# A change to a kernel

A Trainium2 kernel in Tile. Each change is traced through the code before it is run; then its result is given, and at the end why.

## The inputs

From the reference program:

~~~python
kernel_name = 'mk_gps_d1_gnn_r8_cf39e1'
~~~

The reference program's inputs, by name, type and shape:

~~~text
x: float32 [12500, 256]
src: int32 [200000]
dst: int32 [200000]
edge_weight: float32 [200000]
L0_gnn_W: float32 [256, 256]
L0_gnn_b: float32 [256]
L0_mix_Wqkv: float32 [1536, 256]
L0_mix_Wout: float32 [256, 512]
L0_mix_bout: float32 [256]
L0_ffn_gate_w: float32 [256, 8]
L0_ffn_gate_b: float32 [8]
L0_ffn_w1: float32 [8, 256, 1024]
L0_ffn_b1: float32 [8, 1024]
L0_ffn_w2: float32 [8, 1024, 256]
L0_ffn_b2: float32 [8, 256]
~~~

## The kernel

This version passes the check below. Parts that the changes do not touch are left out, as marked.

~~~python
from contextlib import ExitStack
import concourse.bass as bass
import concourse.tile as tile
from concourse import mybir
from concourse.bass import ds
from concourse._compat import with_exitstack
F32 = mybir.dt.float32
BF = mybir.dt.bfloat16
I32 = mybir.dt.int32
AF = mybir.ActivationFunctionType
OP = mybir.AluOpType
AX = mybir.AxisListType
PSUM = bass.MemoryType.PSUM
DRAM = bass.MemoryType.DRAM
Off = bass.IndirectOffsetOnAxis
N, D, NE = 12500, 256, 200000
# ... lines 17 to 23 stand in the diff
NS = NB + NB % 2
EB = 125
EC = NE // EB
# ... lines 27 to 37 stand in the diff
FMAX = 3.4028234663852886e38
MAGIC = 12582912.0
@with_exitstack
def gps_layer(ctx: ExitStack, tc: tile.TileContext, x, src, dst, ew, gW, gb, Wqkv, Wout, bout,
              gate_w, gate_b, w1, b1, w2, b2, out):
    nc = tc.nc
    V, S, G, T, SY = nc.vector, nc.scalar, nc.gpsimd, nc.tensor, nc.sync
    ctx.enter_context(tc.manual_schedule())
    cst = ctx.enter_context(tc.tile_pool(name="cst", bufs=1))
    dram = ctx.enter_context(tc.tile_pool(name="dram", bufs=1, space=DRAM))
# ... lines 48 to 54 stand in the diff
    dif = cst.tile([128, 128], I32, name="dif")
    G.iota(dif, pattern=[[1, 128]], base=0, channel_multiplier=-1)
    ident = cst.tile([128, 128], F32, name="ident")
    V.tensor_scalar(ident, dif, 0.0, None, op0=OP.is_equal)
    identb = cst.tile([128, 128], BF, name="identb")
    V.tensor_copy(identb, ident)
    lows = cst.tile([128, 128], BF, name="lows")
    V.tensor_scalar(lows, dif, 0.0, None, op0=OP.is_gt)
    lowi = cst.tile([128, 128], BF, name="lowi")
    V.tensor_scalar(lowi, dif, 0.0, None, op0=OP.is_ge)
    onesb = cst.tile([128, 128], BF, name="onesb")
    V.memset(onesb, 1.0)
    iof = cst.tile([128, 128], F32, name="iof")
    G.iota(iof, pattern=[[1, 128]], base=0, channel_multiplier=0, allow_small_or_imprecise_dtypes=True)
    iob = cst.tile([128, 128], BF, name="iob")
    V.tensor_copy(iob, iof)
    ut_i = cst.tile([128, CT, CT + 1], I32, name="ut_i")
    G.iota(ut_i, pattern=[[-1, CT], [1, CT + 1]], base=0, channel_multiplier=0)
    U = cst.tile([128, CT, CT + 1], BF, name="U")
    V.tensor_scalar(U, ut_i, 0.0, None, op0=OP.is_gt)
    bias = cst.tile([128, D], F32, name="bias")
    bias2 = cst.tile([128, D], F32, name="bias2")
    SY.dma_start(bias, bcast(gb, 128, D))
    SY.dma_start(bias2, bcast(bout, 128, D))
    V.tensor_add(bias, bias, bias2)
    epsc = cst.tile([128, 1], F32, name="epsc")
    V.memset(epsc, EPS)
    Mw = cst.tile([128, 2, D], F32, name="Mw")
    zr = cst.tile([128, 4096], F32, name="zr")
    G.memset(zr, 0.0)
    def zero_lists():
        flat = L_d.rearrange("a b -> (a b)")
        tot = LRR * 2
        per = tot // 128
        v = flat.rearrange("(p q) -> p q", p=128)
        for q in range(0, per, 4096):
            SY.dma_start(v[:, q:min(per, q + 4096)], zr[:, :min(per, q + 4096) - q])
    wp = ctx.enter_context(tc.tile_pool(name="wp", bufs=1))
    WgT = wp.tile([128, 2, D], F32, name="WgT")
    WkvT = wp.tile([128, 2, 2 * H * DH], F32, name="WkvT")
    WoT = wp.tile([128, 4, D], F32, name="WoT")
    Wq = wp.tile([128, 4, D], F32, name="Wq")
    with tc.tile_pool(name="pw", bufs=2) as pw, tc.tile_pool(name="pwp", bufs=2, space=PSUM) as pwp:
        wg = pw.tile([128, 2, D], F32, name="wg")
        SY.dma_start(wg, gW.rearrange("(a p) c -> p a c", p=128))
        SY.dma_start(Wq, Wqkv[0:512].rearrange("(a p) c -> p a c", p=128))
        wo = pw.tile([128, 2, 512], F32, name="wo")
        SY.dma_start(wo, Wout.rearrange("(a p) c -> p a c", p=128))
        cent = pw.tile([128, 128], F32, name="cent")
        V.tensor_copy(cent, ident)
        for h in range(2):
            hs = slice(h * 64, h * 64 + 64)
            V.tensor_scalar(cent[hs, hs], cent[hs, hs], -1.0 / DH, None, op0=OP.add)
        wkv = pw.tile([128, 8, D], F32, name="wkv")
        SY.dma_start(wkv, Wqkv[512:1536].rearrange("(a p) c -> p a c", p=128))
        for a in range(2):
            p = pwp.tile([128, 2, 128], F32, name="p")
            for c in range(2):
                T.transpose(p[:, c, :], wg[:, a, c * 128:(c + 1) * 128], ident)
            S.activation(WgT[:, :, a * 128:(a + 1) * 128], p, AF.Copy)
        for a in range(4):
            p = pwp.tile([128, 2, 128], F32, name="p")
            for c in range(2):
                T.transpose(p[:, c, :], wo[:, c, a * 128:(a + 1) * 128], ident)
            S.activation(WoT[:, a, :], p.rearrange("p a b -> p (a b)"), AF.Copy)
        for a in range(8):
            p = pwp.tile([128, 2, 128], F32, name="p")
            for c in range(2):
                T.matmul(p[:, c, :], wkv[:, a, c * 128:(c + 1) * 128], cent, start=True, stop=True)
            S.activation(WkvT[:, :, a * 128:(a + 1) * 128], p, AF.Copy)
    ecst = ctx.enter_context(ExitStack())
    ep = ecst.enter_context(tc.tile_pool(name="ep", bufs=1))
    key = ep.tile([EB, EC], F32, name="key")
    sbh = ep.tile([EB, EC], BF, name="sbh")
    wv = ep.tile([EB, EC], F32, name="wv")
    SY.dma_start(wv, ew.rearrange("(p c) -> p c", p=EB))
    with tc.tile_pool(name="ep0", bufs=1) as ep0:
        si = ep0.tile([EB, EC], I32, name="si")
        di = ep0.tile([EB, EC], I32, name="di")
        SY.dma_start(si, src.rearrange("(p c) -> p c", p=EB))
        SY.dma_start(di, dst.rearrange("(p c) -> p c", p=EB))
        sf = ep0.tile([EB, EC], F32, name="sf")
        sb = ep0.tile([EB, EC], F32, name="sb")
        V.tensor_copy(sf, si)
        V.tensor_scalar(sb, sf, 1.0 / B, -(B - 1) / (2 * B), op0=OP.mult, op1=OP.add)
        V.tensor_scalar(sb, sb, MAGIC, None, op0=OP.add)
        V.tensor_scalar(sb, sb, MAGIC, None, op0=OP.subtract)
        V.tensor_copy(sbh, sb)
        V.scalar_tensor_tensor(sf, sb, -float(B), sf, op0=OP.mult, op1=OP.add)
# ... lines 144 to 158 stand in the diff
        def sort_one(c):
            cs = slice(c * CT, (c + 1) * CT)
            O[c] = so.tile([EB, CT, NS], BF, name="O", bufs=4)
            V.tensor_tensor(O[c], iob[:EB, None, :NS].to_broadcast([EB, CT, NS]),
                            sbh[:, cs, None].to_broadcast([EB, CT, NS]), op=OP.is_equal)
        def sort_hot(c):
            pf = sps.tile([NS, CT + 1], F32, name="pf", bufs=2)
            for t in range(CT):
                T.matmul(pf, O[c][:, t, :], U[:EB, t, :], start=(t == 0), stop=(t == CT - 1))
            Of[c] = so.tile([EB, CT, NS], F32, name="Of", bufs=5)
            S.activation(Of[c], O[c], AF.Copy)
# ... lines 170 to 176 stand in the diff
            V.tensor_tensor(cnt[:, 1:2], cnt[:, 1:2], pf[:, CT:CT + 1], op=OP.max)
        def sort_count(c):
            cb[c] = so.tile([EB, CT, NS], BF, name="cb")
            for g in range(4):
                pc = sps.tile([EB, 4, NS], F32, name="pc", bufs=2)
                T.matmul(pc, lows[:EB, :EB], O[c][:, 4 * g:4 * g + 4, :], start=True, stop=False)
                for t in range(4):
                    T.matmul(pc[:, t, :], cc[c][:, 4 * g + t:4 * g + t + 1].to_broadcast([NS, EB]),
                             identb[:NS, :NS], start=False, stop=(t == 3))
                S.activation(cb[c][:, 4 * g:4 * g + 4, :], pc, AF.Copy)
        def sort_rank(c):
            cs = slice(c * CT, (c + 1) * CT)
            V.tensor_tensor(cb[c], cb[c], O.pop(c), op=OP.mult)
            f5 = so.tile([EB, CT, NS // 2], BF, name="f5")
            V.tensor_tensor(f5, cb[c][:, :, :NS // 2], cb[c][:, :, NS // 2:], op=OP.add)
            rk = so.tile([EB, CT], BF, name="rk")
            with nc.allow_low_precision("one term of the sum is not zero"):
                V.tensor_reduce(rk, f5, axis=AX.X, op=OP.add)
            R = so.tile([EB, CT, RC], BF, name="R")
            V.tensor_tensor(R, iob[:EB, None, :RC].to_broadcast([EB, CT, RC]),
                            rk[:, :, None].to_broadcast([EB, CT, RC]), op=OP.is_equal)
            Rm[c] = so.tile([EB, CT, RC, 2], F32, name="Rm", bufs=3)
            G.tensor_tensor(Rm[c][:, :, :, 0], R, key[:, cs, None].to_broadcast([EB, CT, RC]), op=OP.mult)
            G.tensor_tensor(Rm[c][:, :, :, 1], R, wv[:, cs, None].to_broadcast([EB, CT, RC]), op=OP.mult)
        def sort_place(c):
            pm = sps.tile([NS, RC, 2], F32, name="pm")
            for t in range(CT):
                T.matmul(pm, Of[c][:, t, :], Rm[c][:, t], start=(t == 0), stop=(t == CT - 1))
            ms = so.tile([NS, RC, 2], F32, name="ms", bufs=3)
# ... lines 206 to 212 stand in the diff
            for i in range(NCH + 5):
                if 0 <= i - 5 < NCH:
                    sort_store(i - 5, ms.pop(i - 5))
                if i < NCH:
                    sort_one(i)
                if 0 <= i - 1 < NCH:
                    sort_sum(i - 1, pf.pop(i - 1))
                    sort_count(i - 1)
                yield
                if 0 <= i - 4 < NCH:
                    ms[i - 4] = sort_place(i - 4)
                if i < NCH:
                    pf[i] = sort_hot(i)
# ... lines 226 to 278 stand in the diff
        V.tensor_scalar(ov[:, 1:2], cnt[:, 1:2], float(RC), None, op0=OP.is_gt)
        po = sps.tile([2, NS], F32, name="pf", bufs=2)
        T.matmul(po, ov, ident[:NS, :NS], start=True, stop=True)
        o1 = so.tile([2, 1], F32, name="o1")
        V.tensor_reduce(o1, po, axis=AX.X, op=OP.max)
        po2 = sps.tile([1, 2], F32, name="pm")
        T.matmul(po2, o1, ident[:2, :2], start=True, stop=True)
        o2 = so.tile([1, 1], F32, name="o2")
        V.tensor_reduce(o2, po2, axis=AX.X, op=OP.max)
        bad = cst.tile([1, 1], I32, name="bad")
        V.tensor_copy(bad, o2)
    ecst.close()
    badv = nc.values_load(bad[0:1, 0:1], min_val=0, max_val=1)
    with tc.If(badv > 0):
        with tc.tile_pool(name="fb", bufs=1) as fb, tc.tile_pool(name="fbp", bufs=1, space=PSUM) as fbp:
            zero_lists()
            with tc.For_i(0, EC) as i:
                s_i = fb.tile([EB, 1], I32, name="s_i")
                d_i = fb.tile([EB, 1], I32, name="d_i")
                w_i = fb.tile([EB, 1], F32, name="w_i")
                for t, a in ((s_i, src), (d_i, dst), (w_i, ew)):
                    SY.dma_start(t, a.rearrange("(c p) -> c p", p=EB)[ds(i, 1), :].rearrange("c p -> p c"))
                m = fb.tile([EB, D], F32, name="m")
                G.indirect_dma_start(out=m, out_offset=None, in_=z_d[:, :], in_offset=Off(ap=d_i[:, :1], axis=0))
                V.tensor_scalar(m, m, w_i, None, op0=OP.mult)
                s_f = fb.tile([EB, 1], F32, name="s_f")
                V.tensor_copy(s_f, s_i)
                pe = fbp.tile([EB, EB], F32, name="pe")
                T.matmul(pe, s_f.to_broadcast([EB, EB]), ident[:EB, :EB], start=True, stop=True)
                eq = fb.tile([EB, EB], F32, name="eq")
                V.tensor_scalar(eq, pe, s_f, None, op0=OP.is_equal)
                pq = fbp.tile([EB, D], F32, name="pq")
                T.matmul(pq, eq, m, start=True, stop=True)
                low = fb.tile([EB, EB], F32, name="low")
                V.tensor_scalar(low, dif[:EB, :EB], 0.0, None, op0=OP.is_lt)
                V.tensor_tensor(low, low, eq, op=OP.mult)
                du = fb.tile([EB, 1], F32, name="du")
                V.tensor_reduce(du, low, axis=AX.X, op=OP.add)
                V.tensor_scalar(du, du, BIG, None, op0=OP.mult)
                w_x = fb.tile([EB, 1], I32, name="w_x")
                V.tensor_tensor(w_x, du, s_f, op=OP.add)
                cur = fb.tile([EB, D], F32, name="cur")
                G.indirect_dma_start(out=cur, out_offset=None, in_=xr_d[:, :], in_offset=Off(ap=s_i[:, :1], axis=0))
                V.tensor_add(cur, cur, pq)
                G.indirect_dma_start(out=xr_d[:, :], out_offset=Off(ap=w_x[:, :1], axis=0), in_=cur, in_offset=None,
                                     bounds_check=N - 1, oob_is_err=False)
    rcst = ctx.enter_context(ExitStack())
    gp = rcst.enter_context(tc.tile_pool(name="gp", bufs=2))
    ap_ = rcst.enter_context(tc.tile_pool(name="ap_", bufs=2))
    rp = rcst.enter_context(tc.tile_pool(name="rp", bufs=2))
    ps = rcst.enter_context(tc.tile_pool(name="ps", bufs=1, space=PSUM))
    gwt = rp.tile([128, 2, E], F32, name="gwt", bufs=1)
    SY.dma_start(gwt, gate_w.rearrange("(a p) e -> p a e", p=128))
    gbt = rp.tile([128, E], F32, name="gbt", bufs=1)
    SY.dma_start(gbt, bcast(gate_b, 128, E))
    rev = rp.tile([128, E], F32, name="rev", bufs=1)
    V.tensor_scalar(rev, iof[:, :E], -1.0, float(E), op0=OP.mult, op1=OP.add)
    lim = rp.tile([128, E], F32, name="lim", bufs=1)
    V.tensor_scalar(lim, iof[:, :E], float(CAP), float(CAP), op0=OP.mult, op1=OP.add)
    base = rp.tile([128, E], F32, name="base", bufs=1)
    V.tensor_scalar(base, iof[:, :E], float(CAP), -1.0, op0=OP.mult, op1=OP.add)
    tok = rp.tile([128, 1], F32, name="tok", bufs=1)
    G.iota(tok, pattern=[[1, 1]], base=1, channel_multiplier=1, allow_small_or_imprecise_dtypes=True)
# ... lines 342 to 530 stand in the diff
        b1r = xw.tile([E * F // 128, 128], F32, name="b1r", bufs=1)
        SY.dma_start(b1r, b1.rearrange("e (f p) -> (e f) p", p=128))
        pb = xps.tile([128, 512], F32, name="pb", bufs=1)
        T.transpose(pb[:, :64], b1r, ident[:64, :64])
        b1t = xw.tile([128, E, F // 128], F32, name="b1t", bufs=1)
        S.activation(b1t.rearrange("p a b -> p (a b)"), pb[:, :64], AF.Copy)
        b2t = xw.tile([128, E * D], F32, name="b2t", bufs=1)
        SY.dma_start(b2t, bcast(b2, 128, E * D))
        for e in range(E):
            w1t = xw.tile([128, 2, F], F32, name="w1t")
            SY.dma_start(w1t, w1[e].rearrange("(a p) f -> p a f", p=128))
            w2t = xw.tile([128, 8, D], F32, name="w2t")
            SY.dma_start(w2t, w2[e].rearrange("(a p) d -> p a d", p=128))
            for s0 in range(0, CAP, 512):
                ns = min(512, CAP - s0)
                nt = (ns + 127) // 128
                rt = xp.tile([128, 4, RW], F32, name="rt")
                full = ns // 128
                r0 = e * CAP + s0
                if full:
                    SY.dma_start(rt[:, :full], rb_d[r0:r0 + full * 128].rearrange("(a p) c -> p a c", p=128))
                if ns % 128:
                    SY.dma_start(rt[:ns % 128, full], rb_d[r0 + full * 128:r0 + ns])
                xt = xp.tile([128, 2, 512], F32, name="ext")
                for i in range(nt):
                    n = min(128, ns - i * 128)
                    pt = xps.tile([128, 2, 128], F32, name="ept")
                    for c in range(2):
                        T.transpose(pt[:, c, :n], rt[:n, i, c * 128:(c + 1) * 128], ident[:n, :n])
                    S.activation(xt[:, :, i * 128:i * 128 + n], pt[:, :, :n], AF.Copy)
                hT = xp.tile([128, 8, 512], F32, name="hT")
                for f in range(8):
                    ph = xps.tile([128, 512], F32, name="ph")
                    for c in range(2):
                        T.matmul(ph[:, :ns], w1t[:, c, f * 128:(f + 1) * 128], xt[:, c, :ns],
                                 start=(c == 0), stop=(c == 1))
                    S.activation(hT[:, f, :ns], ph[:, :ns], AF.Relu, bias=b1t[:, e, f:f + 1])
                for i in range(nt):
                    n = min(128, ns - i * 128)
                    py = xps.tile([128, D], F32, name="epy")
                    for f in range(8):
                        T.matmul(py[:n], hT[:, f, i * 128:i * 128 + n], w2t[:, f, :], start=(f == 0), stop=(f == 7))
                    y = xp.tile([128, D], F32, name="y")
                    V.tensor_tensor(y[:n], py[:n], b2t[:n, e * D:(e + 1) * D], op=OP.add)
                    V.tensor_scalar(y[:n], y[:n], rt[:n, i, 2 * D:2 * D + 1], None, op0=OP.mult)
                    u = xp.tile([128, D], F32, name="u")
                    V.tensor_scalar(u[:n], y[:n], FMAX, 1.0e4, op0=OP.is_gt, op1=OP.mult)
                    v2 = xp.tile([128, D], F32, name="v2")
                    V.tensor_scalar(v2[:n], y[:n], -FMAX, -1.0e4, op0=OP.is_lt, op1=OP.mult)
                    V.tensor_tensor(u[:n], u[:n], v2[:n], op=OP.add)
                    fin = xp.tile([128, D], I32, name="fin")
                    V.tensor_scalar(fin[:n], y[:n], 0.0, 0.0, op0=OP.mult, op1=OP.is_equal)
                    V.copy_predicated(u[:n], fin[:n], y[:n])
                    V.tensor_tensor(u[:n], u[:n], rt[:n, i, D:2 * D], op=OP.add)
                    ti = xp.tile([128, 1], F32, name="ti")
                    V.tensor_scalar(ti[:n], rt[:n, i, 2 * D + 1:2 * D + 2], 0.0, BIG, op0=OP.is_equal, op1=OP.mult)
                    tj = xp.tile([128, 1], I32, name="tj")
                    V.scalar_tensor_tensor(tj[:n], rt[:n, i, 2 * D + 1:2 * D + 2], -1.0, ti[:n], op0=OP.add,
                                           op1=OP.add)
                    G.indirect_dma_start(out=out, out_offset=Off(ap=tj[:n, :1], axis=0), in_=u[:n], in_offset=None,
                                         bounds_check=N - 1, oob_is_err=False)
_INS = ["x", "src", "dst", "edge_weight", "L0_gnn_W", "L0_gnn_b", "L0_mix_Wqkv", "L0_mix_Wout", "L0_mix_bout",
        "L0_ffn_gate_w", "L0_ffn_gate_b", "L0_ffn_w1", "L0_ffn_b1", "L0_ffn_w2", "L0_ffn_b2"]
def kernel(**inputs):
# ... lines 595 to 599 left out
    for name in _INS:
        a = np.ascontiguousarray(inputs[name])
        arrays[f"in_{name}_dram"] = a
        args.append(nc.dram_tensor(f"in_{name}_dram", a.shape, mybir.dt.from_np(a.dtype), kind="ExternalInput").ap())
    args.append(nc.dram_tensor("out_0_dram", (N, D), F32, kind="ExternalOutput").ap())
# ... lines 605 to 608 left out
~~~

## The check

Each version is built for the chip and then run in the instruction-level simulator with its race detector on. The run must end, and the outputs must be finite and agree with the reference within bounds. A version can fail by a data race, a semaphore race, a deadlock, NaN or inf, wrong values, a read of memory that it has not written, or a refusal by the build. The simulator fills memory that was never written with NaN and refuses most reads of bytes that still belong to an earlier tile. Tile gives a tile its slot at its first write; tiles of one tag take their slots in the order in which the code first writes them, while other ready work may be reordered; a deadlock over slots is found when the kernel is built. The race detector takes semaphore waits and drains, with what follows from them, as order. Queue order serves between TensorE's matmuls and transposes, except in the row-tile case below; on another engine it does not order a compute instruction's write after an earlier compute instruction's read, whatever the distance. It also counts as data races, when nothing orders them, two engines on one PSUM bank and 32-partition quadrant, reads included; two matmuls from different row tiles of one tiling mode into one bank and quadrant; and two Pool instructions in which different Q7 cores both read or both write the same 16 partitions, the cores being counted from each operand's start partition. A wait on an engine's compute instruction covers its earlier compute instructions. Most reads of SBUF or PSUM bytes last written under another tensor's name are refused, padding included.

## Change 1, to the kernel above

~~~diff
--- before.py
+++ after.py
@@ -17,7 +17,7 @@
 H, DH = 8, 64
 E, F, CAP = 8, 1024, 1954
 EPS = 1e-5
-B = 122
+B = 116
 NB = -(-N // B)
 NL = N - (NB - 1) * B
 NP = NB * B
@@ -27,11 +27,11 @@
 CT = 16
 NCH = EC // CT
 RC = 48
-TB = 17
+TB = 16
 LCAP = TB * 128
 LROW = LCAP + RC
-LRR = -(-NS * LROW // 64) * 64
-GB = 10
+LRR = -(-NS * LROW // (64 * RC)) * 64 * RC
+GB = 12
 RW = 2 * D + 2
 RBR = -(-E * CAP // 128) * 128
 BIG = 1.0e6
@@ -48,7 +48,7 @@
     z_d = dram.tile([NP, D], F32, name="z_d")
     xr_d = dram.tile([NP, D], F32, name="xr_d")
     xt_d = dram.tile([NB, 128, 2 * B], F32, name="xt_d")
-    L_d = dram.tile([LRR, 2], F32, name="L_d")
+    L_d = dram.tile([LRR // RC, 2 * RC], F32, name="L_d")
     rb_d = dram.tile([RBR, RW], F32, name="rb_d")
     def bcast(ap, p, n, off=0):
         return bass.AP(tensor=ap.tensor, offset=ap.offset + off, ap=[[0, p], [1, n]])
@@ -144,15 +144,17 @@
         V.tensor_copy(key, di)
         V.scalar_tensor_tensor(key, key, 128.0, sf, op0=OP.mult, op1=OP.add)
     zero_lists()
-    rbz = rb_d.rearrange("a b -> (a b)").rearrange("(p q) -> p q", p=128)
-    perz = RBR * RW // 128
-    for q in range(0, perz, 4096):
-        n = min(perz, q + 4096) - q
-        SY.dma_start(rbz[:, q:q + n], zr[:, :n])
+    def zero_rows():
+        v = rb_d.rearrange("a b -> (a b)").rearrange("(p q) -> p q", p=128)
+        per = RBR * RW // 128
+        for q in range(0, per, 4096):
+            n = min(per, q + 4096) - q
+            SY.dma_start(v[:, q:q + n], zr[:, :n])
+            yield
     cnt = cst.tile([NS, 2], F32, name="cnt")
     V.memset(cnt, 0.0)
     lbase = cst.tile([NS, 1], F32, name="lbase")
-    G.iota(lbase, pattern=[[1, 1]], base=0, channel_multiplier=LROW, allow_small_or_imprecise_dtypes=True)
+    G.iota(lbase, pattern=[[1, 1]], base=0, channel_multiplier=2 * LROW, allow_small_or_imprecise_dtypes=True)
     with tc.tile_pool(name="so", bufs=2) as so, tc.tile_pool(name="zp", bufs=2) as zp, \
             tc.tile_pool(name="sps", bufs=1, space=PSUM) as sps:
         O, Of, cc, oi, cb, Rm = {}, {}, {}, {}, {}, {}
@@ -170,7 +172,9 @@
             cc[c] = so.tile([NS, CT], BF, name="cc")
             S.activation(cc[c], pf[:, :CT], AF.Copy)
             oi[c] = so.tile([NS, 1], I32, name="oi", bufs=6)
-            V.scalar_tensor_tensor(oi[c], cnt[:, 0:1], float(LCAP), lbase, op0=OP.min, op1=OP.add)
+            of = so.tile([NS, 1], F32, name="of")
+            V.tensor_scalar(of, cnt[:, 0:1], float(LCAP), 2.0, op0=OP.min, op1=OP.mult)
+            V.tensor_add(oi[c], of, lbase)
             return pf
         def sort_sum(c, pf):
             V.tensor_add(cnt[:, 0:1], cnt[:, 0:1], pf[:, CT:CT + 1])
@@ -206,7 +210,7 @@
             S.activation(ms, pm, AF.Copy)
             return ms
         def sort_store(c, ms):
-            G.indirect_dma_start(out=L_d[:, :], out_offset=Off(ap=oi.pop(c)[:, :1], axis=0),
+            G.indirect_dma_start(out=L_d[:, :], out_offset=Off(ap=oi.pop(c)[:, :1], axis=1),
                                  in_=ms.rearrange("p a b -> p (a b)"), in_offset=None)
         def sort_gen():
             pf, ms = {}, {}
@@ -226,53 +230,78 @@
                 if 0 <= i - 2 < NCH:
                     sort_rank(i - 2)
                 yield
+        def z_load(g, xg):
+            nb = min(4, NB - g)
+            xg[g] = zp.tile([B, 4, D], F32, name="xg", bufs=3)
+            if g + nb < NB:
+                SY.dma_start(xg[g][:, :nb], x[g * B:(g + nb) * B].rearrange("(b p) d -> p b d", p=B))
+                return
+            V.memset(xg[g][:, nb - 1], 0.0)
+            if nb > 1:
+                SY.dma_start(xg[g][:, :nb - 1], x[g * B:(NB - 1) * B].rearrange("(b p) d -> p b d", p=B))
+            SY.dma_start(xg[g][:NL, nb - 1], x[(NB - 1) * B:])
         def z_gen():
-            for g in range(0, NB, 4):
+            xg, mv, rs, xn, zs, pt = {}, {}, {}, {}, {}, {}
+            z_load(0, xg)
+            z_load(4, xg)
+            def stats(g):
                 nb = min(4, NB - g)
-                rows = slice(g * B, (g + nb) * B)
-                xg = zp.tile([B, 4, D], F32, name="xg")
-                if g + nb < NB:
-                    SY.dma_start(xg[:, :nb], x[rows].rearrange("(b p) d -> p b d", p=B))
-                else:
-                    V.memset(xg[:, nb - 1], 0.0)
-                    SY.dma_start(xg[:, :nb - 1], x[g * B:(NB - 1) * B].rearrange("(b p) d -> p b d", p=B))
-                    SY.dma_start(xg[:NL, nb - 1], x[(NB - 1) * B:])
+                if g + 8 < NB:
+                    z_load(g + 8, xg)
                 st = zp.tile([B, 4, 6], F32, name="st")
-                mv = zp.tile([B, 4, 2], F32, name="mv")
+                mv[g] = zp.tile([B, 4, 2], F32, name="mv")
                 for b in range(nb):
-                    V.bn_stats(st[:, b], xg[:, b])
+                    V.bn_stats(st[:, b], xg[g][:, b])
                 for b in range(nb):
-                    V.bn_aggr(mv[:, b], st[:, b])
-                rs = zp.tile([B, 4], F32, name="rs")
-                S.activation(rs[:, :nb], mv[:, :nb, 1], AF.Sqrt, bias=epsc[:B])
-                V.reciprocal(rs[:, :nb], rs[:, :nb])
-                xn = zp.tile([B, 4, D], F32, name="xn")
+                    V.bn_aggr(mv[g][:, b], st[:, b])
+                rs[g] = zp.tile([B, 4], F32, name="rs")
+                S.activation(rs[g][:, :nb], mv[g][:, :nb, 1], AF.Sqrt, bias=epsc[:B])
+            def norm(g):
+                nb = min(4, NB - g)
+                V.reciprocal(rs[g][:, :nb], rs[g][:, :nb])
+                xn[g] = zp.tile([B, 4, D], F32, name="xn")
                 for b in range(nb):
-                    V.tensor_scalar(xn[:, b], xg[:, b], mv[:, b, 0:1], rs[:, b:b + 1],
+                    V.tensor_scalar(xn[g][:, b], xg[g][:, b], mv[g][:, b, 0:1], rs[g][:, b:b + 1],
                                     op0=OP.subtract, op1=OP.mult)
                 xr = zp.tile([B, 4, D], F32, name="xr")
-                G.tensor_tensor(xr[:, :nb], xg[:, :nb], bias[:B, None, :].to_broadcast([B, nb, D]), op=OP.add)
-                SY.dma_start(xr_d[rows].rearrange("(b p) d -> p b d", p=B), xr[:, :nb])
+                G.tensor_tensor(xr[:, :nb], xg.pop(g)[:, :nb], bias[:B, None, :].to_broadcast([B, nb, D]), op=OP.add)
+                SY.dma_start(xr_d[g * B:(g + nb) * B].rearrange("(b p) d -> p b d", p=B), xr[:, :nb])
+                zs[g] = zp.tile([B, 4, D], F32, name="zs")
+            def turn(b):
+                p = sps.tile([128, 2, B], F32, name="pt", bufs=1)
+                for c in range(2):
+                    T.transpose(p[:, c, :], xn[b // 4 * 4][:, b % 4, c * 128:(c + 1) * 128], ident[:B, :B])
+                pt[b] = zp.tile([128, 2, B], F32, name="xt", bufs=3)
+                S.activation(pt[b], p, AF.Copy)
+                SY.dma_start(xt_d[b], pt[b].rearrange("p a b -> p (a b)"))
+            def mul(b):
+                g = b // 4 * 4
+                pz = sps.tile([B, D], F32, name="pz", bufs=1)
+                for c in range(2):
+                    T.matmul(pz, pt[b][:, c, :], WgT[:, c, :], start=(c == 0), stop=(c == 1))
+                S.activation(zs[g][:, b % 4], pz, AF.Copy)
+                if b == NB - 1 or b % 4 == 3:
+                    nb = min(4, NB - g)
+                    SY.dma_start(z_d[g * B:(g + nb) * B].rearrange("(b p) d -> p b d", p=B), zs[g][:, :nb])
+            for i in range(NB + 7):
+                if i % 4 == 0 and i < NB:
+                    stats(i)
+                if i % 4 == 2 and 0 <= i - 2 < NB:
+                    norm(i - 2)
+                if 0 <= i - 6 < NB:
+                    mul(i - 6)
+                if 0 <= i - 5 < NB:
+                    turn(i - 5)
                 yield
-                zs = zp.tile([B, 4, D], F32, name="zs")
-                for b in range(nb):
-                    pt = sps.tile([128, 2, B], F32, name="pt", bufs=1)
-                    for c in range(2):
-                        T.transpose(pt[:, c, :], xn[:, b, c * 128:(c + 1) * 128], ident[:B, :B])
-                    xt = zp.tile([128, 2, B], F32, name="xt", bufs=3)
-                    S.activation(xt, pt, AF.Copy)
-                    SY.dma_start(xt_d[g + b], xt.rearrange("p a b -> p (a b)"))
-                    pz = sps.tile([B, D], F32, name="pz", bufs=2)
-                    for c in range(2):
-                        T.matmul(pz, xt[:, c, :], WgT[:, c, :], start=(c == 0), stop=(c == 1))
-                    S.activation(zs[:, b], pz, AF.Copy)
-                    if b % 2:
-                        yield
-                SY.dma_start(z_d[rows].rearrange("(b p) d -> p b d", p=B), zs[:, :nb])
-        zg = z_gen()
-        for _ in sort_gen():
-            next(zg, None)
+        zg, zrg = z_gen(), zero_rows()
+        for i, _ in enumerate(sort_gen()):
+            if i >= 4:
+                next(zg, None)
+            if i > 40 and i % 4 == 0:
+                next(zrg, None)
         for _ in zg:
+            pass
+        for _ in zrg:
             pass
         ov = so.tile([NS, 2], F32, name="ov")
         V.tensor_scalar(ov[:, 0:1], cnt[:, 0:1], float(LCAP), None, op0=OP.is_gt)
@@ -342,189 +371,295 @@
     there = rp.tile([128, 1], F32, name="there", bufs=1)
     V.tensor_scalar(there, tok, float(NL), None, op0=OP.is_le)
     eb = {}
-    NEB = 56
-    def gather_gen():
-        for q in range(-(-NB // GB)):
-            ng = min(GB, NB - q * GB)
-            mt = gp.tile([128, GB, TB, 2], F32, name="mt")
-            lv = bass.AP(tensor=L_d.tensor, offset=L_d[q * GB * LROW:, :].offset,
-                         ap=[[2 * TB, 128], [2 * LROW, ng], [1, 2 * TB]])
-            SY.dma_start(mt[:, :ng].rearrange("p a b c -> p a (b c)"), lv)
-            ki = gp.tile([128, GB, TB], I32, name="ki")
-            V.tensor_copy(ki[:, :ng], mt[:, :ng, :, 0])
-            dsti = gp.tile([128, GB, TB], I32, name="dsti")
-            V.tensor_scalar(dsti[:, :ng], ki[:, :ng], 7, None, op0=OP.logical_shift_right)
-            V.tensor_scalar(ki[:, :ng], ki[:, :ng], 127, None, op0=OP.bitwise_and)
-            sl = gp.tile([128, GB, TB], F32, name="sl")
-            V.tensor_copy(sl[:, :ng], ki[:, :ng])
-            for j in range(ng):
-                b = q * GB + j
-                xb = gp.tile([B, D], F32, name="xb", bufs=3)
-                SY.dma_start(xb, xr_d[b * B:(b + 1) * B])
-                acc = ps.tile([B, D], F32, name="acc", bufs=2)
-                for t in range(TB):
-                    g = gp.tile([128, D], F32, name="g", bufs=10)
-                    G.indirect_dma_start(out=g, out_offset=None, in_=z_d[:, :],
-                                         in_offset=Off(ap=dsti[:, j, t:t + 1], axis=0))
-                    s1 = gp.tile([128, B], F32, name="s1", bufs=4)
-                    V.tensor_scalar(s1, iof[:, :B], sl[:, j, t:t + 1], mt[:, j, t, 1:2],
-                                    op0=OP.is_equal, op1=OP.mult)
-                    T.matmul(acc, s1, g, start=(t == 0), stop=(t == TB - 1))
-                    yield None
-                eb[b] = gp.tile([B, D], F32, name="eb", bufs=NEB)
-                V.tensor_tensor(eb[b], acc, xb, op=OP.add)
-                yield b
+    NEB = 60
+    NT = NB * TB
+    LEAD = 10
+    mt, dsti, sl, acc, gt, st1 = {}, {}, {}, {}, {}, {}
+    def lists(q):
+        ng = min(GB, NB - q * GB)
+        mt[q] = gp.tile([128, GB, TB, 2], F32, name="mt", bufs=3)
+        lv = bass.AP(tensor=L_d.tensor, offset=L_d.offset + q * GB * LROW * 2,
+                     ap=[[2 * TB, 128], [2 * LROW, ng], [1, 2 * TB]])
+        SY.dma_start(mt[q][:, :ng].rearrange("p a b c -> p a (b c)"), lv)
+        ki = gp.tile([128, GB, TB], I32, name="ki")
+        V.tensor_copy(ki[:, :ng], mt[q][:, :ng, :, 0])
+        dsti[q] = gp.tile([128, GB, TB], I32, name="dsti", bufs=3)
+        V.tensor_scalar(dsti[q][:, :ng], ki[:, :ng], 7, None, op0=OP.logical_shift_right)
+        V.tensor_scalar(ki[:, :ng], ki[:, :ng], 127, None, op0=OP.bitwise_and)
+        sl[q] = gp.tile([128, GB, TB], F32, name="sl", bufs=3)
+        V.tensor_copy(sl[q][:, :ng], ki[:, :ng])
+    def fetch(i):
+        b, t = divmod(i, TB)
+        q, j = divmod(b, GB)
+        gt[i] = gp.tile([128, D], F32, name="g", bufs=LEAD + 2)
+        G.indirect_dma_start(out=gt[i], out_offset=None, in_=z_d[:, :], in_offset=Off(ap=dsti[q][:, j, t:t + 1], axis=0))
+    def select(i):
+        b, t = divmod(i, TB)
+        q, j = divmod(b, GB)
+        st1[i] = gp.tile([128, B], F32, name="s1", bufs=5)
+        V.tensor_scalar(st1[i], iof[:, :B], sl[q][:, j, t:t + 1], mt[q][:, j, t, 1:2], op0=OP.is_equal, op1=OP.mult)
+    xb = {}
+    def add(i):
+        b, t = divmod(i, TB)
+        if t == 0:
+            xb[b] = gp.tile([B, D], F32, name="xb", bufs=3)
+            SY.dma_start(xb[b], xr_d[b * B:(b + 1) * B])
+            acc[b] = ps.tile([B, D], F32, name="acc", bufs=2)
+        T.matmul(acc[b], st1.pop(i), gt.pop(i), start=(t == 0), stop=(t == TB - 1))
+    def keep(b):
+        eb[b] = gp.tile([B, D], F32, name="eb", bufs=NEB)
+        V.tensor_tensor(eb[b], acc.pop(b), xb.pop(b), op=OP.add)
     def attn_gen():
         dots = ps.tile([128, 4, 128], F32, name="dots")
-        for b in range(NB):
-            xt = ap_.tile([128, 2, B], F32, name="axt", bufs=3)
-            SY.dma_start(xt.rearrange("p a b -> p (a b)"), xt_d[b])
-            ss = ap_.tile([B, 16], F32, name="ss")
-            pk = []
-            sq = ap_.tile([B, 16, DH], F32, name="sq")
-            kv = ap_.tile([B, 2, 512], F32, name="kv")
-            for u in range(2):
-                p = ps.tile([B, 512], F32, name="kvp", bufs=2)
-                pk.append(p)
-                for c in range(2):
-                    T.matmul(p, xt[:, c, :], WkvT[:, c, u * 512:(u + 1) * 512], start=(c == 0), stop=(c == 1))
-                S.activation(sq[:, u * 8:u * 8 + 8, :].rearrange("p a b -> p (a b)"), p, AF.Square)
-                if u == 0:
-                    S.activation(kv[:, 0], p, AF.Copy)
-                yield
-            V.tensor_reduce(ss, sq, axis=AX.X, op=OP.add)
-            V.tensor_scalar(ss, ss, 1.0 / DH, EPS, op0=OP.mult, op1=OP.add)
-            V.tensor_tensor(ss[:, :8], ss[:, :8], ss[:, 8:], op=OP.mult)
-            S.activation(ss[:, :8], ss[:, :8], AF.Sqrt)
-            V.reciprocal(ss[:, :8], ss[:, :8])
-            V.tensor_tensor(kv[:, 1].rearrange("p (a b) -> p a b", a=8), pk[1].rearrange("p (a b) -> p a b", a=8),
-                            ss[:, :8, None].to_broadcast([B, 8, DH]), op=OP.mult)
-            yield
-            for h in range(4):
+        xt, sq, kv, ss = {}, {}, {}, {}
+        def load(b):
+            xt[b] = ap_.tile([128, 2, B], F32, name="axt", bufs=4)
+            SY.dma_start(xt[b].rearrange("p a b -> p (a b)"), xt_d[b])
+        def half(b, u):
+            if u == 0:
+                kv[b] = ap_.tile([B, 2, 512], F32, name="kv", bufs=3)
+                sq[b] = ap_.tile([B, 16, DH], F32, name="sq")
+            p = ps.tile([B, 512], F32, name="kvp", bufs=2)
+            for c in range(2):
+                T.matmul(p, xt[b][:, c, :], WkvT[:, c, u * 512:(u + 1) * 512], start=(c == 0), stop=(c == 1))
+            S.activation(sq[b][:, u * 8:u * 8 + 8, :].rearrange("p a b -> p (a b)"), p, AF.Square)
+            S.activation(kv[b][:, u], p, AF.Copy)
+        def var(b):
+            ss[b] = ap_.tile([B, 16], F32, name="ss")
+            V.tensor_reduce(ss[b], sq.pop(b), axis=AX.X, op=OP.add)
+            V.tensor_scalar(ss[b], ss[b], 1.0 / DH, EPS, op0=OP.mult, op1=OP.add)
+            V.tensor_tensor(ss[b][:, :8], ss[b][:, :8], ss[b][:, 8:], op=OP.mult)
+            S.activation(ss[b][:, :8], ss[b][:, :8], AF.Sqrt)
+        def scale(b):
+            s = ss.pop(b)
+            V.reciprocal(s[:, :8], s[:, :8])
+            v = kv[b][:, 1].rearrange("p (a b) -> p a b", a=8)
+            V.tensor_tensor(v, v, s[:, :8, None].to_broadcast([B, 8, DH]), op=OP.mult)
+        def dot(b, hh):
+            for h in hh:
                 hs = slice(h * 128, h * 128 + 128)
-                T.matmul(dots[:, h, :], kv[:, 0, hs], kv[:, 1, hs], start=(b == 0 and h == 0),
+                T.matmul(dots[:, h, :], kv[b][:, 0, hs], kv[b][:, 1, hs], start=(b == 0 and h == 0),
                          stop=(b == NB - 1 and h == 3), skip_group_check=True)
-            yield
+        load(0)
+        load(1)
+        for i in range(NB + 2):
+            if i + 2 < NB:
+                load(i + 2)
+            if i < NB:
+                half(i, 0)
+            yield 1750
+            if 0 <= i - 1 < NB:
+                var(i - 1)
+            yield 0
+            if 0 <= i - 2 < NB:
+                dot(i - 2, (0, 1))
+            yield 440
+            if i < NB:
+                half(i, 1)
+            yield 1750
+            if 0 <= i - 1 < NB:
+                scale(i - 1)
+            yield 0
+            if 0 <= i - 2 < NB:
+                dot(i - 2, (2, 3))
+            yield 440
         db = ap_.tile([128, 4, 128], F32, name="db", bufs=1)
         V.memset(db, 0.0)
         for u in range(2):
             us = slice(u * 64, u * 64 + 64)
             S.activation(db[us, :, us], dots[us, :, us], AF.Copy, scale=1.0 / N)
         Tt = ap_.tile([128, 4, D], F32, name="Tt", bufs=1)
+        yield 0
         for h in range(4):
             p = ps.tile([128, D], F32, name="kvp", bufs=2)
             T.matmul(p, db[:, h, :], Wq[:, h, :], start=True, stop=True)
             S.activation(Tt[:, h, :], p, AF.Copy)
-            yield
+            yield 440
         for c in range(2):
             p = ps.tile([128, D], F32, name="kvp", bufs=2)
             for h in range(4):
                 T.matmul(p, Tt[:, h, c * 128:(c + 1) * 128], WoT[:, h, :], start=(h == 0), stop=(h == 3))
             S.activation(Mw[:, c, :], p, AF.Copy)
-            yield
-    RG = 5
+            yield 1750
+    RG = 4
+    NG = NB // RG
+    assert NG * RG == NB
     def route_gen():
-        for q in range(-(-NB // RG)):
-            nr = min(RG, NB - q * RG)
-            last = (q + 1) * RG >= NB
-            row = rp.tile([B, RG, RW], F32, name="row")
-            st = rp.tile([B, RG, 6], F32, name="rst")
-            mv = rp.tile([B, RG, 2], F32, name="rmv")
-            rs = rp.tile([B, RG], F32, name="rrs")
-            lg = rp.tile([B, RG, E], F32, name="lg")
-            for j in range(nr):
-                b = q * RG + j
-                while b not in eb:
-                    yield False
-                xt = rp.tile([128, 2, B], F32, name="rxt", bufs=3)
-                SY.dma_start(xt.rearrange("p a b -> p (a b)"), xt_d[b])
-                py = ps.tile([B, D], F32, name="py")
-                for c in range(2):
-                    T.matmul(py, xt[:, c, :], Mw[:, c, :], start=(c == 0), stop=(c == 1))
-                V.tensor_tensor(row[:, j, D:2 * D], py, eb.pop(b), op=OP.add)
-                V.bn_stats(st[:, j], row[:, j, D:2 * D])
-                V.bn_aggr(mv[:, j], st[:, j])
-                yield True
-            S.activation(rs[:, :nr], mv[:, :nr, 1], AF.Sqrt, bias=epsc[:B])
-            V.reciprocal(rs[:, :nr], rs[:, :nr])
-            for j in range(nr):
+        A = {}
+        def bc(a):
+            return a[:, :, None].to_broadcast([B, RG, E])
+        def bce(a):
+            return a[:B, None, :].to_broadcast([B, RG, E])
+        def load(b):
+            A["xt", b] = rp.tile([128, 2, B], F32, name="rxt", bufs=5)
+            SY.dma_start(A["xt", b].rearrange("p a b -> p (a b)"), xt_d[b])
+        def mix(b):
+            q, j = divmod(b, RG)
+            if j == 0:
+                A["row", q] = rp.tile([B, RG, RW], F32, name="row", bufs=4)
+                A["mv", q] = rp.tile([B, RG, 2], F32, name="rmv", bufs=3)
+            row = A["row", q]
+            if b + 2 < NB:
+                load(b + 2)
+            py = ps.tile([B, D], F32, name="py", bufs=2)
+            xt = A.pop(("xt", b))
+            for c in range(2):
+                T.matmul(py, xt[:, c, :], Mw[:, c, :], start=(c == 0), stop=(c == 1))
+            A["py", b] = py
+        def stat(b):
+            q, j = divmod(b, RG)
+            row = A["row", q]
+            V.tensor_tensor(row[:, j, D:2 * D], A.pop(("py", b)), eb.pop(b), op=OP.add)
+            st = rp.tile([B, 6], F32, name="rst")
+            V.bn_stats(st, row[:, j, D:2 * D])
+            V.bn_aggr(A["mv", q][:, j], st)
+            if j == RG - 1:
+                A["rs", q] = rp.tile([B, RG], F32, name="rrs")
+                S.activation(A["rs", q], A["mv", q][:, :, 1], AF.Sqrt, bias=epsc[:B])
+                if q < NG - 1:
+                    SY.dma_start(out[q * RG * B:(q + 1) * RG * B].rearrange("(b p) d -> p b d", p=B),
+                                 row[:, :, D:2 * D])
+                else:
+                    SY.dma_start(out[q * RG * B:(NB - 1) * B].rearrange("(b p) d -> p b d", p=B),
+                                 row[:, :RG - 1, D:2 * D])
+                    SY.dma_start(out[(NB - 1) * B:], row[:NL, RG - 1, D:2 * D])
+        def norm(q):
+            rs, mv, row = A.pop(("rs", q)), A.pop(("mv", q)), A["row", q]
+            V.reciprocal(rs, rs)
+            for j in range(RG):
                 V.tensor_scalar(row[:, j, :D], row[:, j, D:2 * D], mv[:, j, 0:1], rs[:, j:j + 1],
                                 op0=OP.subtract, op1=OP.mult)
-                pt = ps.tile([128, 2, B], F32, name="py")
-                for c in range(2):
-                    T.transpose(pt[:, c, :], row[:, j, c * 128:(c + 1) * 128], ident[:B, :B])
-                lt = rp.tile([128, 2, B], F32, name="lt")
-                S.activation(lt, pt, AF.Copy)
-                pl = ps.tile([B, E], F32, name="pl")
-                for c in range(2):
-                    T.matmul(pl, lt[:, c, :], gwt[:, c, :], start=(c == 0), stop=(c == 1))
-                V.tensor_tensor(lg[:, j], pl, gbt[:B], op=OP.add)
-                yield True
-            nf = nr - 1 if last else nr
-            SY.dma_start(out[q * RG * B:(q * RG + nf) * B].rearrange("(b p) d -> p b d", p=B), row[:, :nf, D:2 * D])
-            if last:
-                SY.dma_start(out[(NB - 1) * B:], row[:NL, nf, D:2 * D])
-                if nr < RG:
-                    V.memset(lg[:, nr:], 0.0)
+        def turn(q, j):
+            p = ps.tile([128, 2, B], F32, name="pt")
+            for c in range(2):
+                T.transpose(p[:, c, :], A["row", q][:, j, c * 128:(c + 1) * 128], ident[:B, :B])
+            A["lt", q, j] = rp.tile([128, 2, B], F32, name="lt", bufs=3)
+            S.activation(A["lt", q, j], p, AF.Copy)
+        def logit(q, j):
+            if j == 0:
+                A["pl", q] = ps.tile([B, RG + 1, E], F32, name="pl")
+            lt = A.pop(("lt", q, j))
+            for c in range(2):
+                T.matmul(A["pl", q][:, j], lt[:, c, :], gwt[:, c, :], start=(c == 0), stop=(c == 1))
+        def soft(q):
+            lg = A["lg", q] = rp.tile([B, RG, E], F32, name="lg", bufs=3)
+            V.tensor_tensor(lg, A.pop(("pl", q))[:, :RG], bce(gbt), op=OP.add)
             m = rp.tile([B, RG], F32, name="m")
-            t3 = rp.tile([B, RG, E], F32, name="t3")
-            oh = rp.tile([B, RG, E], F32, name="oh")
-            ohb = rp.tile([B, 2 * RG + 1, E], BF, name="ohb")
-            sm = rp.tile([B, RG], F32, name="sm")
-            pr = row[:, :, 2 * D]
-            def bc(a):
-                return a[:, :, None].to_broadcast([B, RG, E])
-            def bce(a):
-                return a[:B, None, :].to_broadcast([B, RG, E])
             V.tensor_reduce(m, lg, axis=AX.X, op=OP.max)
             V.tensor_tensor(lg, lg, bc(m), op=OP.subtract)
             S.activation(lg, lg, AF.Exp)
+        def pick(q):
+            lg, row = A.pop(("lg", q)), A["row", q]
+            pr = row[:, :, 2 * D]
+            sm = rp.tile([B, RG], F32, name="sm")
+            t3 = rp.tile([B, RG, E], F32, name="t3")
             V.tensor_reduce(sm, lg, axis=AX.X, op=OP.add)
             V.reciprocal(sm, sm)
             V.tensor_tensor(lg, lg, bc(sm), op=OP.mult)
             V.tensor_reduce(pr, lg, axis=AX.X, op=OP.max)
             V.tensor_tensor(t3, lg, bc(pr), op=OP.is_equal)
             V.tensor_tensor(t3, t3, bce(rev), op=OP.mult)
-            V.tensor_reduce(m, t3, axis=AX.X, op=OP.max)
-            V.tensor_tensor(oh, bce(rev), bc(m), op=OP.is_equal)
-            if last:
-                V.tensor_scalar(oh[:, nf], oh[:, nf], there[:B], None, op0=OP.mult)
-                if nr < RG:
-                    V.memset(oh[:, nr:], 0.0)
+            V.tensor_reduce(sm, t3, axis=AX.X, op=OP.max)
+            oh = A["oh", q] = rp.tile([B, RG, E], F32, name="oh", bufs=3)
+            V.tensor_tensor(oh, bce(rev), bc(sm), op=OP.is_equal)
+            if q == NG - 1:
+                V.tensor_scalar(oh[:, RG - 1], oh[:, RG - 1], there[:B], None, op0=OP.mult)
+            ohb = A["ohb", q] = rp.tile([B, 2 * RG + 1, E], BF, name="ohb")
             V.memset(ohb, 0.0)
             V.tensor_copy(ohb[:, RG:2 * RG], oh)
-            yield True
-            pp = ps.tile([B, RG + 1, E], F32, name="pl")
+        def place(q):
+            ohb = A.pop(("ohb", q))
+            pp = A["pp", q] = ps.tile([B, RG + 1, E], F32, name="pl")
             T.matmul(pp, lowi[:B, :B], ohb[:, RG:], start=True, stop=False)
             for d in range(1, RG + 1):
                 T.matmul(pp, onesb[:B, :B], ohb[:, RG - d:2 * RG + 1 - d], start=False, stop=(d == RG))
+        def slot(q):
+            pp, oh, row = A.pop(("pp", q)), A.pop(("oh", q)), A["row", q]
+            t3 = rp.tile([B, RG, E], F32, name="t4")
+            s = rp.tile([B, RG], F32, name="rsl")
+            m = rp.tile([B, RG], F32, name="rsm")
             V.tensor_tensor(t3, pp[:, :RG], bce(base), op=OP.add)
             V.tensor_tensor(base[:B], base[:B], pp[:, RG], op=OP.add)
             V.tensor_tensor(t3, t3, oh, op=OP.mult)
-            sl = rp.tile([B, RG], F32, name="rsl")
-            V.tensor_reduce(sl, t3, axis=AX.X, op=OP.add)
+            V.tensor_reduce(s, t3, axis=AX.X, op=OP.add)
             V.tensor_tensor(t3, oh, bce(lim), op=OP.mult)
             V.tensor_reduce(m, t3, axis=AX.X, op=OP.add)
-            V.tensor_tensor(m, sl, m, op=OP.is_ge)
-            si = rp.tile([B, RG], I32, name="rsi")
-            V.scalar_tensor_tensor(si, m, BIG, sl, op0=OP.mult, op1=OP.add)
-            for j in range(nr):
+            V.tensor_tensor(m, s, m, op=OP.is_ge)
+            si = A["si", q] = rp.tile([B, RG], I32, name="rsi", bufs=3)
+            V.scalar_tensor_tensor(si, m, BIG, s, op0=OP.mult, op1=OP.add)
+            for j in range(RG):
                 V.tensor_scalar(row[:, j, 2 * D + 1:2 * D + 2], tok[:B], float((q * RG + j) * B), None, op0=OP.add)
-            for j in range(nr):
-                G.indirect_dma_start(out=rb_d[:, :], out_offset=Off(ap=si[:, j:j + 1], axis=0), in_=row[:, j],
-                                     in_offset=None, bounds_check=E * CAP - 1, oob_is_err=False)
-            yield True
+        def send(q, j):
+            G.indirect_dma_start(out=rb_d[:, :], out_offset=Off(ap=A["si", q][:, j:j + 1], axis=0),
+                                 in_=A["row", q][:, j], in_offset=None, bounds_check=E * CAP - 1, oob_is_err=False)
+        load(0)
+        load(1)
+        for i in range(NG + 4):
+            def ok(k):
+                return 0 <= i - k < NG
+            for j in range(RG):
+                b = i * RG + j
+                while b < NB and b not in eb:
+                    yield None
+                if ok(0):
+                    mix(b)
+                    yield 870
+                if ok(1):
+                    if j == 0:
+                        norm(i - 1)
+                        yield 0
+                    turn(i - 1, j)
+                    yield 300
+                if ok(3):
+                    send(i - 3, j)
+                if ok(0):
+                    stat(b)
+                    yield 0
+                if ok(2):
+                    if j == 0:
+                        soft(i - 2)
+                    if j == 1:
+                        pick(i - 2)
+                    if j == 2:
+                        place(i - 2)
+                    if j == 3:
+                        slot(i - 2)
+                    yield 100
+                if ok(1):
+                    logit(i - 1, j)
+                    yield 60
     ag, rg = attn_gen(), route_gen()
-    attn_done = False
-    for b in gather_gen():
-        if not attn_done:
-            attn_done = next(ag, "end") == "end"
-        else:
-            next(rg, None)
-    for _ in ag:
-        pass
-    for _ in rg:
-        pass
+    bg = ag
+    SLOT, OWN = 1040, 435
+    credit = 0
+    lists(0)
+    for i in range(min(LEAD, NT)):
+        fetch(i)
+    select(0)
+    select(1)
+    for i in range(NT):
+        if i % (GB * TB) == GB * TB // 2 and i // (GB * TB) + 1 < -(-NB // GB):
+            lists(i // (GB * TB) + 1)
+        if i + LEAD < NT:
+            fetch(i + LEAD)
+        if i + 2 < NT:
+            select(i + 2)
+        add(i)
+        if i % TB == 1 and i > TB:
+            keep(i // TB - 1)
+        credit = min(credit + SLOT - OWN, 2000)
+        while credit > 0 and bg is not None:
+            c = next(bg, "end")
+            if c == "end":
+                bg = rg if bg is ag else None
+            elif c is None:
+                break
+            else:
+                credit -= c
+    keep(NB - 1)
+    for bg in (ag, rg):
+        for _ in bg:
+            pass
     rcst.close()
     with tc.tile_pool(name="xw", bufs=2) as xw, tc.tile_pool(name="xp", bufs=2) as xp, \
             tc.tile_pool(name="xps", bufs=2, space=PSUM) as xps:
~~~

### Trace

**Step 1, the hunks.**
- Constants: B 122→116, TB 17→16, GB 10→12, and LRR rounded to 64·RC.
- `L_d` becomes `[LRR // RC, 2 * RC]`.
- The zeroing of `rb_d` becomes the generator `zero_rows`; `lbase` steps by `2 * LROW`.
- `sort_hot`: a new tile `of`, with `oi` counted in single elements.
- `sort_store`: the offset moves to `axis=1`.
- `z_gen`: pipelined into `z_load`, `stats`, `norm`, `turn`, `mul`; `xg` has bufs 3 and PSUM `pz` goes from 2 to 1.
- Gather: split into `lists`, `fetch`, `select`, `add`, `keep`; new bufs for `mt`, `dsti`, `sl`, `g`, `s1`, `eb`.
- Attention: staged; `kv` has bufs 3, `axt` bufs 4, and a second copy is made from `kvp`.
- Routing: staged; RG 4, `row` bufs 4, PSUM `py` bufs 2, a new PSUM tag `pt`, and `pl` shared by logits and ranks.
- Driver: a credit loop.

**Step 2, constants.** 107·116 = 12412, so NB = 108, NL = 88, NP = 12528 and NS = 108. 108/4 = 27 = NG, so the assert `NG * RG == NB` holds. 108/12 = 9 list groups. LCAP = 2048 and LROW = 2096. NS·LROW = 226368, and LRR rounds to 74·3072 = 227328. `L_d` is [4736, 96]. In `zero_lists`, per = 454656/128 = 3552, one DMA. The bucket rounding for r = 115 gives k + 0.4957, which still rounds to k.

**Step 3, list scatter.** Does `axis=1` still address the right place? The last dimension steps one element, so an index counts floats. `of` = 2·min(cnt, 2048) and `lbase` = 4192·p. For p = 107 the largest start is 448544 + 4096 = 452640, and 96 floats end at 452736, below 454656. Each row of `ms` has 96 floats, the new row width. The values are exact in fp32. A partition's window ends at 2·(2048+48) = 4192, exactly at the next partition's start, so no element is named twice in one DMA. The reader uses `q * GB * LROW * 2` with strides 2·TB and 2·LROW, in the same unit: 128·32 = 4096 floats, or LCAP pairs. Expected bin load is 1856 with deviation about 43, so 2048 is rarely passed, and `bad` covers that case.

**Step 4, sort PSUM.** `pf` 2, `pc` 2 (4·108·4 = 1728 bytes, one bank), `pm` 1, `pt` 1, `pz` 1: seven banks of eight. This pool fits.

**Step 5, z pipeline.** At i = 0: `stats(0)` loads group 8. At i = 2: `norm(0)`, which pops `xg[0]`. At i = 5: `turn(0)`. At i = 6: `mul(0)`, then `turn(1)`. Is `pt[b]` written before `mul(b)` reads it? `turn(b)` runs at trip b+5 and `mul(b)` at b+6, so yes. `xg` with three buffers: groups 0, 4, 8 fill them; group 12 is loaded at i = 4, after `xg[0]`'s last reader at i = 2. `zs` for group 4 is named at i = 6, while `mul(3)` at i = 9 still writes group 0's; two buffers suffice. `xn` of group 0 is last read by `turn(3)` at i = 8, and group 8's `xn` appears at i = 10. The last trip, i = 114, performs `mul(108-1)` only when i−6 < 108: at i = 113 `mul(107)` runs and stores the last group. The last group, g = 104, has nb = 4; its last block is zeroed by the memset and then loaded for 88 rows.

**Step 6, gather.** `fetch` runs ten ahead with 12 buffers and `select` two ahead with 5. Is a group's list ready? With 192 trips per group, `lists(1)` runs at i = 96 and the first fetch needing it is at i = 182. `mt` with three buffers covers the old readers. `keep(b)` runs at trip 16(b+1)+1, after `acc[b+1]` opened in the second bank; the following `acc` opens at 16(b+2), later. These counts close.

**Step 7, SBUF in the gather phase.** The total is near the limit, so it is added in bytes with 32-byte padding.
- cst: 25056, of which `zr` is 16384. wp: 18432.
- gp: `mt` 4608, `ki` 1536, `dsti` 2304, `sl` 2304, `g` 12288, `s1` 2400, `xb` 3072, `eb` 61440, together 89952.
- ap_: `axt` 3712, `ss` 128, `sq` 8192, `kv` 12288, `db` 2048, `Tt` 4096, together 30464.
- rp: `row` 32896, `rxt` 4640, `lt` 2784, small tiles about 2432, together 42752.

The sum is 206656. The Trainium skill, on its SBUF page, gives about 208 KiB usable, that is 212992. About 6 KiB remain, so SBUF is not refused.

**Step 8, PSUM in the gather phase.** The pool is `ps = tc.tile_pool(name="ps", bufs=1, space=PSUM)`. Which tags does it now hold?
- `acc[b] = ps.tile([B, D], ..., bufs=2)`: 1024 bytes each, padded to a bank, 2 banks.
- `dots = ps.tile([128, 4, 128], F32)`: 2048 bytes, 1 bank.
- `p = ps.tile([B, 512], ..., name="kvp", bufs=2)`: 2048 bytes each, 2 banks.
- `py = ps.tile([B, D], ..., name="py", bufs=2)`: 2 banks.
- `p = ps.tile([128, 2, B], F32, name="pt")`: 928 bytes padded, 1 bank.
- `A["pl", q]` and `A["pp", q]`, both named `pl`: 1 bank.

The sum is 2+1+2+2+1+1 = 9 banks. The skill's PSUM page gives 8 banks of 2 KiB per partition. The old code had `acc` 2, `dots` 1, `kvp` 2, `py` 1 (transposes included, under name `py`), `pl` 1: seven. The change adds two.

**Step 9, can nine become eight?** Could `dots` or `kvp` be dead before `py` and `pt` are used? In time, yes: `bg = ag` must end before `rg` starts. But all six tags belong to one pool, open until `rcst.close()`, and without `offset=` slots are shared only within a tag. No name coincides between attention and routing tiles. Two tiles of at most 1024 bytes cannot share a bank either, since each slot is padded to one. Nothing in the printed lines removes a bank.

**Step 10, remaining places.** In attention, `half(i, 1)` writes `kv[:, 1]` from ScalarE and `scale` multiplies it in place one trip later; `dot` follows another trip later, and three `kv` buffers hold. In routing, `pl` with one buffer: `soft(i-2)` reads the logits at j = 0, before `logit(i-1, 0)` opens the next tile in that trip. At j = 2 `place(i-2)` asks for the same single slot under `pp`, while `logit(i-1, 2)` and `logit(i-1, 3)` still write the logits tile opened at j = 0, which is read only by `soft` in the next trip. The slot at j = 2 therefore needs the release of a tile whose later accessors stand behind `place` on the TensorE queue. This would be a slot cycle found at the build, if the pool fitted at all.

**Step 11, weighing.** There are two build-time candidates. The nine-bank pool is an arithmetic excess, independent of any schedule. The `pl` cycle would end as a deadlock, but arises in ordering the instructions. Space for the pool's tags must be found as well, and whether the builder reports it before or after the slot ordering is the one uncertainty. The forecast is that the build refuses the kernel for lack of PSUM space, with a deadlock over `pl` as the second possibility.

Verdict before the run: the build refuses it (chance of passing: 3 in 100).

### Result

The version was refused by the build.

~~~text
ValueError: Not enough space for pool "ps" with 18 kb per partition, max_allocated=0 in MemoryType.PSUM. There was 8 banks left
  Pool allocated at kernel.py:358
  line 741, in kernel: gps_layer(tc, *args)
~~~

## Trying a fix

Step 8 found it: the six tags of pool "ps" need nine 2 KiB banks, the message's 18 kb, against "8 banks left". Removing `pt` alone leaves step 10's slot cycle between `pl` and `pp`, so both routing tiles move onto attention's idle `kvp` and `dots` slots.

~~~diff
--- before.py
+++ after.py
@@ -531,5 +531,5 @@
                                 op0=OP.subtract, op1=OP.mult)
         def turn(q, j):
-            p = ps.tile([128, 2, B], F32, name="pt")
+            p = ps.tile([128, 2, B], F32, name="kvp", bufs=2)
             for c in range(2):
                 T.transpose(p[:, c, :], A["row", q][:, j, c * 128:(c + 1) * 128], ident[:B, :B])
@@ -570,5 +570,5 @@
         def place(q):
             ohb = A.pop(("ohb", q))
-            pp = A["pp", q] = ps.tile([B, RG + 1, E], F32, name="pl")
+            pp = A["pp", q] = ps.tile([B, RG + 1, E], F32, name="dots")
             T.matmul(pp, lowi[:B, :B], ohb[:, RG:], start=True, stop=False)
             for d in range(1, RG + 1):
~~~

The pool becomes `acc` 2, `dots` 1, `kvp` 2, `py` 2, `pl` 1: eight banks. Attention ends before routing writes, and each `pp` is read by `slot` before the next `place`; `pl` holds only logits. Attention should end near block 50, below the 60 slots of `eb`. Remaining risks are the narrow SBUF margin and the `axis=1` scatter, neither yet run. Chance of passing: 80 in 100.

The patched version passed the check.

The pass confirms that eight banks suffice and that the slots and lists hold in the simulator; the patched version was not run on a chip. The patch cures the shortage: the `pt` edit takes the ninth bank away, and the `dots` edit does not change the count. It keeps every staged part of the change, and the borrowed slots tie routing to the end of attention, an order the driver already had. The `dots` edit was not run alone, so its need rests on step 10, not on a run.

## Why change 1 failed

The deciding rule comes from the skill's PSUM page: a partition has eight banks of 2 KiB. Each slot of the pool is padded to one bank, and without `offset=` slots are shared only within a tag, so attention ending before routing starts frees nothing for routing's own tags. Before the change the transposes shared the single `py` slot with the mix, and the pool held seven banks; the new tag `pt` and the second `py` slot make nine.

On a chip. The build refuses this version, so no program exists and nothing reaches a chip.

The trace in hindsight. The forecast was right. Step 8 decided it with its count of banks, and step 9 closed the escape by noting that without `offset=` slots are shared only within a tag. The result settles the doubt of step 11: the space shortage is reported first. The slot cycle of step 10 was never run. The slot conflict behind it is in the code: `place(i - 2)` takes `pl` at j = 2 while the tile opened by `logit(i - 1, 0)` still awaits `logit(i - 1, 2)`, `logit(i - 1, 3)` and the next trip's `soft`. It is a deadlock because those `logit` calls must stay behind `place` in code order under the kernel's `tc.manual_schedule()`, so they cannot be moved ahead as ready work; no run shown tests this. The patched version lacks the conflict, since `pp` now takes the `dots` slot, idle once attention is over.

To carry over. When a change adds a PSUM tag or raises `bufs` on one, add up slots times banks over every tag of each open pool and compare with eight. Where one single-slot tag serves two kinds of tile, also check that the first is fully read before the second is written.
